# A change to a kernel

A Trainium2 kernel in raw Bass. Each change is traced through the code before it is run; then its result is given, and at the end why.

## The inputs

The reference program's inputs, by name, type and shape:

~~~text
L0_attn_dense: float32 [32, 256, 128]
L0_attn_adj_rows: int32 [16384]
L0_attn_adj_cols: int32 [16384]
L0_attn_adj_vals: float32 [16384]
L0_attn_wq: float32 [128, 32]
L0_attn_wk: float32 [128, 32]
L0_attn_wv_w: float32 [128, 128]
L0_attn_wv_b: float32 [128]
L0_attn_qkv_w: float32 [128, 1536]
L0_attn_out_w: float32 [512, 128]
L0_attn_out_b: float32 [128]
L0_attn_conv_w: float32 [8, 1, 33, 1]
L0_ffn_rhs: float32 [128, 128]
L1_attn_wq: float32 [128, 128]
L1_attn_bq: float32 [128]
L1_attn_wu: float32 [128, 128]
L1_attn_bu: float32 [128]
L1_ffn_router_w: float32 [128, 8]
L1_ffn_w0_kernel: float32 [8, 128, 688]
L1_ffn_w1_kernel: float32 [8, 128, 688]
L1_ffn_wo_kernel: float32 [8, 688, 128]
~~~

## The kernel

This version passes the check below. Parts that the changes do not touch are left out, as marked.

~~~python
from contextlib import ExitStack
import concourse.bass as bass
from concourse import mybir
F32 = mybir.dt.float32
BF16 = mybir.dt.bfloat16
I32 = mybir.dt.int32
ALU = mybir.AluOpType
ACT = mybir.ActivationFunctionType
AX = mybir.AxisListType
RMAX = bass.bass_isa.ReduceOp.max
RADD = bass.bass_isa.ReduceOp.add
P = 128
D = 128
NB, SEQ = 32, 256
# ... lines 15 to 17 left out
LEAD = 1
# ... lines 19 to 30 left out
E, CAP = 8, 256
# ... lines 32 to 36 left out
AH, AD = 16, 8
AB = SEQ // AH
CT = 256
CB = CT // AB
NC = TG * P // CT
ARENA = 22272
KR = 6 * AD
PB = 8
NPC = TG * P // (PB * AB)
QT = 4 * AB
NQ = 2 * NPC
QUAD = AH * QT
# ... lines 49 to 69 left out
def build(nc, ins, out):
    ctx = ExitStack()
    with ctx:
        def sb(name, shape, dt=F32):
            return ctx.enter_context(nc.sbuf_tensor(name, shape, dt))
        S = Sems(lambda name: ctx.enter_context(nc.semaphore(name)))
# ... lines 76 to 79 left out
        PS = ctx.enter_context(nc.psum_tensor("PS", [P, 8, 512], F32))
        TR = PS[:, 0:2, :].rearrange("p a (t d) -> p (a t) d", d=P)
        H = PS[:, 2:6, :]
        Y = PS[:, 6:8, :]
# ... lines 84 to 93 left out
        pick = sb("pick", [P, 2 * PB], BF16)
        join = sb("join", [P, AD], BF16)
# ... lines 96 to 127 left out
        mxl, sml, rcl = [carve_small((TG,)) for _ in range(3)]
        e18 = carve_small((2, TG))
        gate = [carve_small((2, TG)) for _ in range(2)]
        sel = carve_small((2, TG))
        keep = carve_small((2, TG))
        slot = carve_small((2, TG))
        scf = carve_small((2, TG))
        off = carve_small((2 * (TG + 1), E)).rearrange("p (k t) e -> p k t e", k=2)
        cnt1 = carve_small((E,))
        gidx = [sb("gidx%d" % p, [P, 2, TG], I32) for p in range(2)]
        sidx = [sb("sidx%d" % p, [P, 2, TG], I32) for p in range(2)]
        AR = sb("AR", [P, ARENA])
        class Arena:
            def __init__(self, start):
                self.at = start
            def take(self, shape, dt=F32):
                n = 1
                for v in shape:
                    n *= v
                words = n if dt != BF16 else (n + 1) // 2
                a = AR[:, self.at:self.at + words]
                self.at += words
                assert self.at <= ARENA, self.at
                if dt != F32:
                    a = a.bitcast(dt)
                if len(shape) == 2:
                    a = a.rearrange("p (a b) -> p a b", a=shape[0])
                if len(shape) == 3:
                    a = a.rearrange("p (a b c) -> p a b c", a=shape[0], b=shape[1])
                return a
        ar = Arena(0)
        KA = [ar.take((2, QUAD), BF16) for _ in range(DEPTH)]
        QA = [ar.take((2 * QUAD,), BF16) for _ in range(DEPTH)]
        VA = [ar.take((PB, 2, 32)) for _ in range(2)]
        QP = ar.take((NPC, 3, 2 * QT), BF16)
        EX = Arena(ar.at).take((8, 512))
        hid = [ar.take((HBLK, CAP)) for _ in range(2)]
        gl = [ar.take((512,)) for _ in range(2)]
        osb = ar.take((AH, CT // 4))
        mx = [ar.take((2, PB)) for _ in range(2)]
        mrest, mmid = ar.take((P,)), ar.take((P,), BF16)
        MP = [ar.take((P,), BF16) for _ in range(2)]
# ... lines 170 to 178 stand in the diff
        ohb = ar.take((2, TG * E), BF16)
        raw, lg, t64a, t64b, pos2 = (ar.take((TG, E)), ar.take((TG, E)), ar.take((TG, E)), ar.take((TG, E)),
                                     ar.take((2, TG, E)))
        oh = ar.take((2, TG, E))
        m_end = ar.at
        ar = Arena(0)
        wqkv = ar.take((3 * HEADS * DH,))
        wout = ar.take((4, D))
        qE = ar.take((WQK,))
        kE = ar.take((WQK,))
        wob = ar.take((D,))
        cw = ar.take((4, CONV_K))
        Wadj = ar.take((2, SEQ))
        mT = ar.take((NB * LM,))
        avg = ar.take((SEQ // LSEG // 2,))
        blk = ar.take((P,))
        hmask = ar.take((2, 512))
        ident2 = ar.take((2, P))
        b_keep = ar.at
        er, ecl, ev = ar.take((EC,), I32), ar.take((EC,), I32), ar.take((EC,))
        erf, ecf, evh, evm, evl, evt = [ar.take((EC,)) for _ in range(6)]
        evb = ar.take((EC,), BF16)
        iota = ar.take((SEQ,), BF16)
        iotai = ar.take((SEQ,), I32)
        ER = ar.take((DEEP, SEQ), BF16)
        EK = ar.take((DEEP, SEQ), BF16)
        EV = ar.take((DEEP, 3, SEQ), BF16)
        zrow = ar.take((SEQ,), BF16)
        xq = ar.take((TG, D))
        ar.at = b_keep
        dT0 = ar.take((SEQ,))
        qT0, kT0 = ar.take((4, SEQ)), ar.take((4, SEQ))
        v0 = ar.take((2, 512))
        vTp = ar.take((4, SEQ + 2 * PAD))
        S2 = ar.take((HEADS, 8, LM))
        QL = ar.take((NB * LM,))
        KL = ar.take((NB * LM,))
        p_start = ar.at
        ql0, kl0 = ar.take((4, LM)), ar.take((4, LM))
        XB, XBT, Z, ZT, PTs, U = [ar.take((2, P)) for _ in range(6)]
        bs = ar.take((220,))
        at3 = QL.rearrange("p (h k) -> p h k", h=4)[:, 0:2, :]
# ... lines 221 to 233 left out
        QD = dram("QD", (NPC, 3, P, 2 * QT), BF16)
        KD = dram("KD", (NQ, 3, P, QT), BF16)
        OD = dram("OD", (AD + 1, AH, TG * P))
# ... lines 237 to 246 left out
        for d in range(AD):
            flat.append((bqp[d * AH:(d + 1) * AH, 0:1],
                         ins["L1_attn_bq"].rearrange("(g d o) -> d g o", d=AD, o=1)[d]))
# ... lines 250 to 286 left out
        def ln_act(act, l, g, to=xn):
# ... lines 288 to 290 left out
            def rows(lo):
                if lo == 0:
                    hold(act, S["ln_sc"], l + 1)
# ... lines 294 to 298 left out
        SIDE2 = Y[:, 1, :]
# ... lines 300 to 312 left out
        def turn_act(act, u):
            def half(h):
                act.wait_ge(S["trx"], 2 * u + h + 1)
                act.copy(xnT[:, h * HT * P:(h + 1) * HT * P], SIDE).then_inc(S["xnT"], 1)
# ... lines 317 to 324 left out
        def q_dve(dve, n, g, l, rows, where):
            tmp, side, qT, qI = where
            ch = Chain(dve, S["q_ch"], n * Q_CH)
            def quant():
# ... lines 329 to 335 left out
                if where is ROUND_Q:
# ... lines 337 to 355 left out
        def q_pool(pool, n, where):
            tmp, _, _, qI = where
            hold(pool, S["q_t"], TG * (n + 1))
# ... lines 359 to 381 left out
        def lm_dve(dve, g):
            dve.wait_ge(S["lm_mm"], g + 1)
            dve.tensor_copy(mT[:, bass.ds(g * TG * NLT, TG * NLT)], Y[:, 1, 0:TG * NLT]).then_inc(S["lm_cp"], 1)
        def lm_pe(pe, g):
            pe.wait_ge(S["ln_xn"], TG * (ln2(g) + 1))
            pe.wait_ge(S["lm_cp"], LEAD + g)
            for t in range(TG):
                mm = pe.matmul(Y[:, 1, t * NLT:(t + 1) * NLT], xn[:, t, :], avg, start=True, stop=True)
# ... lines 390 to 439 left out
        def e_turn_act(act, n):
            def half(h):
                act.wait_ge(S["e_tr"], 2 * n + h + 1)
                act.copy(xnT2[:, h * HT * P:(h + 1) * HT * P], SIDE2).then_inc(S["e_xT"], 1)
# ... lines 444 to 542 left out
        def scatter_pool(pool, p, g, before):
            tab = table(p, g)
            hold(pool, S["m_idx%d" % tab], filled(p, g))
            if before is not None:
                for b in range(2):
                    hold(pool, S["m_ld%d" % b], 16 * E // 2 * (before + 1))
# ... lines 549 to 553 left out
        def gather_pool(pool, p, g, n, v):
            hold(pool, S["m_st"], LEAD + 16 * E * (n + 1))
            if not (isinstance(v, int) and v == 0):
                hold(pool, S["m_cmb"], v)
# ... lines 558 to 585 left out
        def experts_dve(dve, n, beside):
            for e in range(E):
                for hp in range(NHP):
                    i = e * NHP + hp
                    beside(i)
                    if n is None:
# ... lines 592 to 599 left out
        def experts_act(act, n, beside):
            def turned(e):
                if e == 0:
                    act.wait_ge(S["m_xt"], n + 1)
                act.copy(xeT[e % 2], PS[:, 0, 0:CAP]).then_inc(S["m_xeT"], 1)
            def across(e):
# ... lines 606 to 609 left out
                act.copy(yT, Y[:, 0, 0:CAP]).then_inc(S["m_yt"], 1)
            def store(p, e):
                if e >= E - 2:
                    act.wait_ge(S["m_yu"], 2 * n + e - (E - 2) + 1)
                act.wait_ge(S["m_st"], LEAD + 16 * (E * n + e))
                act.copy(ysb.rearrange("p a b -> p (a b)"), PS[:, 0, CAP:2 * CAP]).then_inc(S["m_ysb"], 1)
                act.wait_ge(S["m_ysb"], E * n + e + 1)
                act.dma_start(YE[p][e * CAP:(e + 1) * CAP, :].rearrange("(s p) d -> p s d", p=P),
                              ysb).then_inc(S["m_st"], 16)
            p = beside.p
            for e in range(E):
                for hp in range(NHP):
                    i = e * NHP + hp
                    beside(i)
                    if n is None:
# ... lines 625 to 641 left out
            if n is not None:
# ... lines 643 to 645 left out
        def experts_pe(pe, n, beside):
# ... lines 647 to 656 left out
            def second(e):
# ... lines 658 to 660 left out
                for b in range(HBLK):
                    rows = slice(0, P) if b + 1 < HBLK else T1
                    mm = pe.matmul(Y[:, 0, 0:CAP], WO[rows, e, b, :], hid[e % 2][rows, b, :],
# ... lines 664 to 675 left out
            for e in range(E):
                for hp in range(NHP):
                    i = e * NHP + hp
                    beside(i)
                    if n is None:
# ... lines 681 to 700 left out
                if n is not None and e >= 1:
                    second(e - 1)
            if n is not None:
# ... lines 704 to 715 left out
        def experts_open_sp(sp, p, g, n):
            if n is not None:
# ... lines 718 to 720 left out
        def experts_sp(sp, p, n, beside):
            for e in range(E):
                beside(e)
                if n is not None and e >= 2:
                    load_xe(sp, p, n, e)
        A_CH = 2 + NPC * 4 + 4
        NS = NC * CB
        def scored(i):
            return min(NS, i + PB + 6, PB + 2 * (i + 1))
# ... lines 730 to 734 left out
        KP = [tmp[:, 0:TG // 2, :], tmp[:, TG // 2:, :], osb]
        KP = [v.rearrange("p a b -> p (a b)")[:, 0:TG * P // 2].bitcast(BF16) for v in KP]
        def queries(c, b):
            return QA[c % DEPTH].rearrange("p (g b t) -> p b g t", g=AH, b=PB)[:, b]
# ... lines 739 to 743 left out
            ch.link(dve.tensor_copy(QP[:, :, 1, :], by_piece(r1)))
            dve.tensor_tensor(QP[:, :, 2, :], by_piece(r1), QP[:, :, 1, :], ALU.subtract).then_inc(S["a_qp"], 1)
        def afront_act(act, n):
            def half(h):
                act.wait_ge(S["a_q"], 2 * n + h + 1)
                sl = slice(h * 512, (h + 1) * 512)
                act.activation(qTf[:, sl], SIDE, ACT.Identity, bias=bqp[:, 0:1])
                act.activation(QP[:, h * NPC // 2:(h + 1) * NPC // 2, 0, :], by_piece(SIDE), ACT.Identity,
                               bias=bqp[:, 0:1]).then_inc(S["a_hi"], 1)
            return lambda: half(0), lambda: half(1)
        def afront_pe(pe, n, u):
            def half(h):
                if h == 0:
                    pe.wait_ge(S["xnT"], 2 * u + 2)
                else:
                    pe.wait_ge(S["a_hi"], 2 * n + 1)
                for k in range(2):
                    at = h * 512 + k * CT
                    mm = pe.matmul(SIDE[:, k * CT:(k + 1) * CT], wqT[:, :],
                                   xnT[:, at:at + CT].rearrange("p (j r t) -> p r j t", j=4, r=4),
                                   start=True, stop=True)
                mm.then_inc(S["a_q"], 1)
            return lambda: half(0), lambda: half(1)
        def load_kq(sp, n, c):
            kr = KD[2 * c:2 * c + 2].rearrange("q a (d g) t -> (a d) q (g t)", g=AH)
            qr = QD[c].rearrange("a (d g) t -> (a d) (g t)", g=AH)
            for lo, hi, a in ((0, 24, 0), (24, 40, 0), (40, 48, 0)):
                sp.dma_start(KA[c % DEPTH][lo:hi, :, :], kr[a:a + hi - lo, :, :]
                             ).then_inc(S["a_kq%d" % (c % DEPTH)], 16)
            for lo, hi, a in ((0, 8, 0), (8, 16, 0), (16, 24, 0), (24, 32, 8), (32, 40, 8), (40, 48, 16)):
                sp.dma_start(QA[c % DEPTH][lo:hi, :], qr[a:a + hi - lo, :]).then_inc(S["a_kq%d" % (c % DEPTH)], 16)
        def afront_sp(sp, n):
            sp.wait_ge(S["a_qp"], n + 1)
            sp.dma_start(QD.rearrange("c a p t -> p (c a) t"), QP.rearrange("p c a t -> p (c a) t")
                         ).then_inc(S["a_qd"], 16)
            sp.wait_ge(S["a_kp"], 3 * (n + 1))
            for a in range(3):
                sp.dma_start(KD[:, a].rearrange("q p t -> p q t"), KP[a].rearrange("p (q t) -> p q t", t=QT)
                             ).then_inc(S["a_qd"], 16)
            sp.wait_ge(S["a_qd"], 64 * (n + 1))
            for c in range(DEPTH):
                load_kq(sp, n, c)
        def afront_pool(pool, n):
            hold(pool, S["a_qp"], n + 1)
            if not isinstance(n, int) or n > 0:
                hold(pool, S["a_od"], 64 * NC * n)
            for a in range(3):
                for r in range(2):
                    o = KP[a].rearrange("p (c r x j) -> p r c x j", r=2, x=AB, j=4)[:, r]
                    i = QP[:, :, a, r * QT:(r + 1) * QT].rearrange("p c (j t) -> p c t j", j=4)
                    k = pool.tensor_copy(o, i)
# ... lines 795 to 803 stand in the diff
            R = 2 * PB
            def values(c):
                dve.wait_ge(S["a_vt"], NPC * n + c + 1)
                if c >= 2:
                    dve.wait_ge(S["a_slot"], NS * n + PB * (c - 1) + 3)
                dve.tensor_copy(VA[c % 2].rearrange("p b h w -> p (b h) w")[:, :, 0:AD],
                                side_bank(c).rearrange("p (b d) -> p b d", d=AD)).then_inc(S["a_va"], 1)
            def maxima(c, b):
                if PB * c + b < SEP:
                    dve.wait_ge(S["a_s1"], SEP * n + PB * c + b + 1)
                else:
                    dve.wait_ge(S["a_slot"], NS * n + slot_of(PB * c + b) + 1)
                if b == 0 and c >= 2:
                    dve.wait_ge(S["a_mxT"], NPC * n + c - 1)
                dve.tensor_reduce(mx[c % 2][:, :, b], score_bank(c, b).rearrange("p (h q) -> p h q", h=2), AX.X,
                                  ALU.max).then_inc(S["a_mx"], 1)
            def parts(c):
                dve.wait_ge(S["a_mxT"], NPC * n + c + 1)
                if c >= 2:
                    dve.wait_ge(S["a_slot"], PB * (NPC * n + c - 1))
                mt, hi = side_bank(c)[0:R, :], MP[c % 2][0:R, :]
                ch.link(dve.tensor_scalar(hi, mt, -1.0, None, ALU.mult))
                ch.link(dve.scalar_tensor_tensor(mrest[0:R, :], mt, -1.0, hi, ALU.mult, ALU.subtract))
                ch.step(dve.tensor_copy(MP[c % 2][32:32 + R, :], mrest[0:R, :]))
                ch.link(dve.tensor_copy(mmid[0:R, :], mrest[0:R, :]))
                dve.tensor_tensor(MP[c % 2][64:64 + R, :], mrest[0:R, :], mmid[0:R, :],
                                  ALU.subtract).then_inc(S["a_mp"], 1)
            if beside is None:
                return [lambda b=b: maxima(0, b) for b in range(PB)] + [lambda: parts(0), lambda: values(0)]
            done = PB
            for i in range(NS):
                c, li = divmod(i, PB)
                beside(i)
                if n is None:
                    continue
                for j in range(done, scored(i)):
                    maxima(j // PB, j % PB)
                done = scored(i)
                if c + 1 < NPC:
                    if li == 2:
# ... lines 844 to 859 stand in the diff
                if n is None:
                    continue
                act.wait_ge(S["a_slot"], NS * n + i + 1)
                act.activation(EX[:, li, :], H[:, 2 + i % 2, :], ACT.Exp, scale=A_SCALE).then_inc(S["a_ex"], 1)
                if i % 4 == 3 and i > 4:
                    out(i // 16 if i % 16 > 4 else i // 16 - 1, (i // 4 - 1) % 4)
            if n is not None:
                out(NC - 1, 3)
        def attend_pe(pe, n, beside, stored=None):
            def values(c):
                pe.wait_ge(S["a_mp"], NPC * n + max(c, 1))
                for b in range(PB):
                    for h in range(2):
                        j = b * 2 + h
                        mm = pe.matmul(side_bank(c)[:, j * AD:(j + 1) * AD], keys(c, 3 * AD, h, b),
                                       join[0:3 * AD, :], start=True, stop=True)
                mm.then_inc(S["a_vt"], 1)
            def scores(c, b):
# ... lines 878 to 884 stand in the diff
                    mm = pe.matmul(score_bank(c, b)[:, h * 256:(h + 1) * 256], keys(c, P, h, b),
                                   queries(c, b), start=True, stop=True)
                if PB * c + b < SEP:
                    mm.then_inc(S["a_s1"], 1)
            def maxima(c):
                pe.wait_ge(S["a_mx"], PB * (NPC * n + c + 1))
                if c >= 1:
                    pe.wait_ge(S["a_va"], NPC * n + c + 1)
                pe.transpose(side_bank(c)[0:2 * PB, :], mx[c % 2].rearrange("p a b -> p (a b)"),
                             ident[:, :]).then_inc(S["a_mxT"], 1)
            def shifted(i):
                c, b = divmod(i, PB)
                o = H[:, 2 + i % 2, :]
                if i >= 2:
                    pe.wait_ge(S["a_ex"], NS * n + i - 1)
                for h in range(2):
                    pe.matmul(o[:, h * 256:(h + 1) * 256], keys(c, P, h, b), queries(c, b), start=(h == 0),
                              stop=False, skip_group_check=True)
                if b == 0:
                    pe.wait_ge(S["a_mp"], NPC * n + c + 1)
                for q in range(2):
                    mm = pe.matmul(o.rearrange("p (h q t) -> p q h t", h=2, q=2)[:, q],
                                   pick[0:MROWS, q * PB + b:q * PB + b + 1].broadcast_to([MROWS, P]),
                                   MP[c % 2][0:MROWS, :].rearrange("p (o t) -> p o t", o=1).broadcast_to([MROWS, 2, P]),
                                   start=False, stop=True, skip_group_check=True)
                mm.then_inc(S["a_slot"], 1)
            def products(c, r):
                pe.wait_ge(S["a_ex"], PB * (NPC * n + c) + 4 * r + 4)
                if r == 0:
                    pe.wait_ge(S["a_va"], NPC * n + c + 1)
                if c >= 1:
# ... lines 916 to 922 stand in the diff
                if c == NPC - 1 and r == 1:
                    mm.then_inc(S["a_pv"], 1)
            if beside is None:
                return [lambda b=b: scores(0, b) for b in range(PB)] + [lambda: maxima(0), lambda: values(0)]
            done = PB
            for i in range(NS):
                c, li = divmod(i, PB)
                beside(i)
                if n is None:
                    continue
                for j in range(done, scored(i)):
                    scores(j // PB, j % PB)
                done = scored(i)
                shifted(i)
                if c + 1 < NPC:
                    if li == 2:
                        if c == 0:
                            pe.wait_ge(S["m_ysb"], stored)
                        values(c + 1)
                    if li == 5:
                        maxima(c + 1)
                if li == 5:
                    products(c, 0)
                if li == 1 and c >= 1:
                    products(c - 1, 1)
            if n is not None:
                products(NPC - 1, 1)
        def attend_sp(sp, n, beside):
            for c in range(NC):
                beside(c)
                if n is None:
                    continue
                for p in (2 * c, 2 * c + 1):
                    if p + DEPTH < NPC:
                        sp.wait_ge(S["a_slot"], PB * (NPC * n + p + 1))
                        load_kq(sp, n, p + DEPTH)
# ... lines 959 to 965 stand in the diff
            sp.dma_start(nf, OD[0:AD].rearrange("d g t -> (d g) t")).then_inc(S["a_num"], 16)
            for d in range(AD):
                sp.dma_start(xnT[d * AH:(d + 1) * AH, :], OD[AD]).then_inc(S["a_num"], 16)
        def atail_dve(dve, n, g, ch):
            def divide(q):
                sl = slice(q * 256, (q + 1) * 256)
                if q == 0:
                    dve.wait_ge(S["a_num"], 16 * 9 * (n + 1))
                ch.link(dve.reciprocal(xnT[:, sl], xnT[:, sl]))
                dve.tensor_tensor(nf[:, sl], nf[:, sl], xnT[:, sl], ALU.mult).then_inc(S["a_on"], 1)
            def bias():
                xg = X[:, bass.ds(g * TG, TG), :]
                dve.tensor_tensor(xg, xg, bu[:, :].rearrange("p (o d) -> p o d", o=1).broadcast_to([P, TG, D]),
                                  ALU.add).then_inc(S["a_bu"], 1)
            def add(h):
                dve.wait_ge(S["a_bu"], n + 1)
                dve.wait_ge(S["a_y"], 2 * n + h + 1)
                xg = X[:, bass.ds(g * TG + h * HT, HT), :]
                dve.tensor_tensor(xg, xg, side_tiles(), ALU.add).then_inc(S["a_add"], 1)
                if h == 1:
                    dve.wait_ge(S["a_add"], 2 * n + 2)
                    dve.nop().then_inc(S["x_done"], 1)
            return [lambda q=q: divide(q) for q in range(4)] + [lambda: add(0), lambda: add(1), bias]
        def atail_pe(pe, n):
            def half(h):
                pe.wait_ge(S["a_on"], 4 * n + 2 * h + 2)
                if h == 1:
                    pe.wait_ge(S["a_add"], 2 * n + 1)
                for t in range(HT):
                    u = h * HT + t
                    mm = pe.matmul(SIDE[:, t * P:(t + 1) * P], nf[:, u * P:(u + 1) * P], wuT[:, :],
                                   start=True, stop=True)
                mm.then_inc(S["a_y"], 1)
            return lambda: half(0), lambda: half(1)
        def hold(eng, sem, v):
            eng.wait_ge(sem, v)
            eng.sem_inc(S["held"], 1)
        B_STEPS = {
            "b_pe": [("t1", 1), ("qk", 1), ("v", 1), ("a3", 1), ("cs", 1), ("xt", 1), ("a3t", 1), ("a1", 1),
                     ("m3", 1), ("a1t", 1), ("wm", 1), ("o", 1), ("y", 1), ("et", 1), ("qe", 1), ("sc", 1)],
            "b_act": [("dT", 1), ("qT", 1), ("vT", 1), ("a3e", 2), ("ex2", 1), ("XBT", 1), ("a3T", 1),
                     ("a1e", 1), ("a1T", 1), ("qe0", 1), ("eal", 1)],
            "b_dve": [("kT", 1), ("v0", 1), ("nmx3", 1), ("sh", 1), ("sm", 1), ("cmx", 1), ("gm", 1),
                     ("a3n", 1), ("a1s0", 1), ("a1s", 1), ("a1n", 1), ("M3", 1), ("zinv", 1), ("Wm", 2),
                     ("oT", 1), ("enc", 1), ("eT", 1), ("ke0", 1), ("araw", 2), ("nam", 1)],
# ... lines 1011 to 1049 left out
        def b_pe(pe):
# ... lines 1051 to 1065 left out
            for u in range(2):
                mm = pe.matmul(Y[:, u, :], dT0[:, u * P:(u + 1) * P], wqkv[:, 1024:1536], start=True, stop=True)
# ... lines 1068 to 1094 left out
            for c in range(4):
                for j in range(2):
                    mm = pe.matmul(Y[32 * c:32 * c + 32, j, 0:SEQ], ql0[64 * j:64 * j + 64, c, :],
# ... lines 1098 to 1116 left out
            for u in range(2):
                for c in range(4):
                    for j in range(2):
                        mm = pe.matmul(Y[:, j, u * P + c * 32:u * P + c * 32 + 32],
# ... lines 1121 to 1171 left out
            for u in range(2):
                o = Y[:, 0, u * P:(u + 1) * P]
# ... lines 1174 to 1186 left out
            for u in range(2):
                mm = pe.matmul(Y[:, 1, u * SEQ:(u + 1) * SEQ], qe0[0:WQK, u * P:(u + 1) * P], ke0[0:WQK, :],
                               start=True, stop=True)
            mm.then_inc(B("sc")[0], 1)
        def b_act(act):
# ... lines 1192 to 1195 left out
            act.copy(dT0, PS[:, 0, 0:SEQ]).then_inc(B("dT")[0], 1)
# ... lines 1197 to 1201 left out
            act.copy(vTp[:, :, PAD:PAD + SEQ],
                     PS[:, 0:2, :].rearrange("p a (b n) -> p (a b) n", n=SEQ)).then_inc(B("vT")[0], 1)
            for c in range(4):
# ... lines 1205 to 1210 left out
                for i in range(4):
                    act.copy(S2[32 * i:32 * i + 32, 2 * c + 1, :, :],
# ... lines 1213 to 1215 left out
            for hg in range(2):
                act.activation(at3[:, hg, :], Y[:, hg, 0:SEQ], ACT.Exp, bias=nmx3[:, hg:hg + 1],
# ... lines 1218 to 1222 left out
            act.copy(XBT.rearrange("p a b -> p (a b)"), PS[:, 0, 0:2 * P]).then_inc(B("XBT")[0], 1)
            act.wait_ge(*B("a3t", 1))
            act.copy(at3T.rearrange("p a b -> p (a b)"), H[:, 0, :]).then_inc(B("a3T")[0], 1)
# ... lines 1226 to 1228 left out
            act.copy(at1T.rearrange("p a b -> p (a b)"), H[:, 0, :]).then_inc(B("a1T")[0], 1)
# ... lines 1230 to 1232 left out
            with act.Fori(0, PINV) as it:
                act.wait_ge(S["pv_p"], it + 1)
                act.copy(PTs.rearrange("p a b -> p (a b)"), H[:, 1, 0:2 * P]).then_inc(S["pv_pt"], 1)
# ... lines 1236 to 1238 left out
            act.copy(xg0[:, :, :].rearrange("p a b -> p (a b)"), Y[:, 0, 0:2 * P]).then_inc(S["xg0"], 1)
            act.wait_ge(*B("qe", 1))
            act.copy(qe0[0:WQK, :], H[0:WQK, 0, 0:SEQ]).then_inc(B("qe0")[0], 1)
# ... lines 1242 to 1244 left out
        def b_pool(pool):
# ... lines 1246 to 1249 left out
            hold(pool, *B("gm", 1))
            pool.partition_all_reduce(gall, gmx, P, RMAX).then_inc(B("gall")[0], 1)
            hold(pool, *B("araw", 2))
            pool.partition_all_reduce(amx, araw, P, RMAX).then_inc(B("amx")[0], 1)
            hold(pool, *B("eal", 1))
# ... lines 1255 to 1281 left out
        def edges_act(act, g, lo, hi):
            for j in range(lo, hi):
                q = j % DEEP
                hold(act, S["ed_v"], 3 * EG * g + 3 * j + 1)
# ... lines 1286 to 1288 left out
        def b_dve(dve):
# ... lines 1290 to 1299 left out
            dve.tensor_copy(v0, Y).then_inc(B("v0")[0], 1)
# ... lines 1301 to 1311 left out
            ch.link(dve.tensor_reduce(mx3, Y[:, :, 0:SEQ], AX.X, ALU.max))
# ... lines 1313 to 1335 left out
            y4 = Y[:, :, 0:SEQ].rearrange("p j (a k) -> p j a k", k=LM)
# ... lines 1337 to 1396 left out
            for u in range(2):
                dve.tensor_tensor_reduce(out=cacc[:, u, :], in0=Y[:, 1, u * SEQ:(u + 1) * SEQ], in1=Wadj[:, u, :],
# ... lines 1399 to 1410 left out
        EXPERTS = (("m0", 0), ("m1", -2))
# ... lines 1412 to 1414 left out
        class Round:
            def __init__(self, i, r=None):
                self.i, self.r = i, r
            def has(self, d):
                return self.r is not None or 0 <= self.i + d < NG
            def g(self, d):
                return self.i + d if self.r is None else self.r + (self.i + d)
            def run(self, seq, kind, back=0):
                n = 0
                for j in range(FIRST, self.i - back + 1):
                    for name, d in seq:
                        if j == self.i - back and name == kind:
                            return n if self.r is None else self.r * len(seq) + n
                        n += 0 <= j + d < NG
            def heavy(self, kind, d):
                return self.run(EXPERTS, kind) if self.has(d) else None
        class Beside:
            def __init__(self, p=None):
                self.at, self.p = {}, p
            def __call__(self, slot):
                for f in self.at.get(slot, ()):
                    f()
            def put(self, *pairs):
                for slot, f in pairs:
                    self.at.setdefault(slot, []).append(f)
        FIRST_SCORES = [4 + 2 * b for b in range(PB + 2)]
        def hasten(R, heavy, light):
            if R.i != 0:
                return light
            for slot in sorted(light.at):
                heavy.put(*((slot * HP // NS, f) for f in light.at[slot]))
# ... lines 1446 to 1453 left out
        def r1_beside(R):
            if R.has(-2):
                return "m0" if R.r is not None or R.i < NG else "attention" if R.i == NG else "round before"
# ... lines 1457 to 1459 left out
        def round_dve(dve):
            def r1(R):
# ... lines 1462 to 1464 left out
                return [(0, lambda: hold(dve, S["x_done"], NG + R.run(UPDATES, "a", 1) + 1)),
                        (0, ln[0]), (1, ln[1]), (3, ln[2]), *zip((11, 14, 15, 16, 18, 19, 20, 21), rt)]
            def one(R):
# ... lines 1468 to 1470 left out
                if r1_beside(R) == "m0":
                    b.put(*r1(R))
                if R.has(-3):
                    cc = combine_dve(dve, 1, R.g(-3), R.run(SUMS, "c1"))
                    b.put((7, cc[0]), (8, cc[1]), (9, cc[2]), (10, cc[3]))
                n = R.g(-1) if R.has(-1) else None
                ch = None if n is None else Chain(dve, S["a_ch"], n * A_CH + 2)
                if n is not None:
                    b.put(*zip(FIRST_SCORES, attend_dve(dve, n, ch, None)))
                m0, b = b, Beside()
                if R.has(1):
# ... lines 1482 to 1484 left out
                    b.put((8, lambda: hold(dve, S["x_done"], NG + R.run(UPDATES, "q", 1) + 1)),
                          (8, lr[0]), (9, lr[1]), (11, lr[2]), *zip((26, 28, 36, 38, 41, 42, 44, 45), rt))
                b = hasten(R, m0, b)
                if R.has(0):
                    cc = combine_dve(dve, 0, R.g(0), R.run(SUMS, "c0"))
                    b.put((32, cc[0]), (33, cc[1]), (34, cc[2]), (35, cc[3]))
                if r1_beside(R) == "attention":
                    b.put(*r1(R))
# ... lines 1493 to 1495 left out
                if R.has(-1):
                    ta = atail_dve(dve, n, n, ch)
                    b.put((2, ta[6]), (4, ta[0]), (4, ta[1]), (5, ta[2]), (5, ta[3]), (7, ta[4]), (9, ta[5]))
                if R.has(2):
# ... lines 1500 to 1504 left out
                    b.put((0, le[0]), (1, le[1]), (2, le[2]), (9, ee[0]), (10, ee[1]), (12, ee[2]), (13, ee[3]),
                          (13, lambda: hold(dve, S["x_done"], NG + R.run(UPDATES, "e") + 1)),
                          (13, lq_[0]), (14, lq_[1]), (15, lq_[2]), (18, qq[0]), (20, qq[1]), (21, qq[2]), (22, qq[3]))
                if R.has(0):
                    g = R.g(0)
                    la = ln_dve(dve, L_MAIN + R.run(NORMS, "a"), g)
                    b.put((3, lambda: hold(dve, S["x_done"], NG + R.run(UPDATES, "c0") + 1)),
                          (3, la[0]), (4, la[1]), (6, la[2]),
                          (19, lambda: afront_dve(dve, g, Chain(dve, S["a_ch"], g * A_CH))))
                if R.i == NG:
                    b.put(*((late(slot), f) for slot, f in r1(NEXT)))
                experts_dve(dve, R.heavy("m1", -2), b)
                if n is not None:
                    assert ch.k == A_CH - 2
            rounds(dve, one)
        def round_act(act):
            def r1(R):
                g = R.g(-2)
                ln = ln_act(act, L_MAIN + R.run(NORMS, "r1"), g)
                tr = turn_act(act, R.run(TURNS, "r1"))
                return [(2, ln[0]), *zip((4, 4, 5, 5), ln[1:]), (7, tr[0]), (9, tr[1]),
                        (12, lambda: route_act(act, R.run(ROUTES, "r1")))]
            def one(R):
                if R.i == 0:
                    act.wait_ge(S["a_ones"], ONES)
                b = Beside(0)
                if r1_beside(R) == "m0":
                    b.put(*r1(R))
                m0, b = b, Beside()
                if R.has(1):
                    g = R.g(1)
                    lr = ln_act(act, L_MAIN + R.run(NORMS, "r0"), g)
                    t0 = turn_act(act, R.run(TURNS, "r0"))
                    b.put((10, lr[0]))
                    if R.has(-2):
                        b.put((16, lambda: hold(act, S["m_scatter1"], 256 * (R.g(-2) + 1))))
                    elif R.i == 0:
                        b.put((16, lambda: hold(act, S["m_scatter0"], 256)))
                    b.put(*zip((16, 17, 18, 19), lr[1:]), (21, t0[0]), (23, t0[1]),
                          (27, lambda: route_act(act, R.run(ROUTES, "r0"))))
                b = hasten(R, m0, b)
                if r1_beside(R) == "attention":
# ... lines 1547 to 1553 stand in the diff
                    la = ln_act(act, L_MAIN + R.run(NORMS, "a"), g)
                    ta = turn_act(act, R.run(TURNS, "a"))
                    fa = afront_act(act, g)
                    b.put((5, la[0]))
                    if R.has(1):
                        b.put((7, lambda: hold(act, S["m_scatter0"], 256 * (R.g(1) + 1))))
                    b.put(*zip((7, 7, 8, 8), la[1:]), (12, ta[0]), (14, ta[1]), (15, fa[0]), (18, fa[1]))
                if R.has(2):
                    ge = R.g(2)
                    le = ln_act(act, L_MAIN + R.run(NORMS, "e"), ge, xn2)
                    lq_ = ln_act(act, L_MAIN + R.run(NORMS, "q"), ge, xn2)
                    te = e_turn_act(act, ge)
                    ee = e_act(act, ge)
                    if R.has(0):
                        b.put((6, lambda: hold(act, S["m_cmb"], R.run(SUMS, "c0") + 1)))
                    b.put((1, le[0]), *zip((3, 3, 4, 4), le[1:]), (6, te[0]), (7, te[1]),
                          (10, ee[0]), (11, ee[1]), (11, ee[2]), (14, lq_[0]),
                          (16, lambda: act.wait_ge(S["e_fin"], ge + 1)), *zip((16, 16, 17, 17), lq_[1:]))
                if R.i == NG:
                    b.put((late(4), lambda: hold(act, S["m_scatter1"], 256 * (NG - 1))))
                    b.put(*((late(slot), f) for slot, f in r1(NEXT)))
                experts_act(act, R.heavy("m1", -2), b)
            rounds(act, one)
        def round_pe(pe):
            def r1(R):
                u = R.run(TURNS, "r1")
                tr = turn_pe(pe, L_MAIN + R.run(NORMS, "r1"), u)
                rt = route_pe(pe, u, R.run(ROUTES, "r1"))
                return [(6, tr[0]), (8, tr[1]), (10, rt[0]), (17, rt[1])]
            def one(R):
                b = Beside()
                if r1_beside(R) == "m0":
                    b.put(*r1(R))
                n = R.g(-1) if R.has(-1) else None
                if n is not None:
                    if R.has(1):
                        b.put((FIRST_SCORES[0], lambda: pe.wait_ge(S["x_done"], NG + R.run(UPDATES, "q", 1) + 1)))
                    b.put(*zip(FIRST_SCORES, attend_pe(pe, n, None)))
                m0, b = b, Beside()
                if R.has(1):
                    g = R.g(1)
                    t0 = turn_pe(pe, L_MAIN + R.run(NORMS, "r0"), R.run(TURNS, "r0"))
                    rt = route_pe(pe, R.run(TURNS, "r0"), R.run(ROUTES, "r0"))
                    b.put((20, t0[0]), (22, t0[1]), (24, rt[0]), (40, rt[1]))
                b = hasten(R, m0, b)
                if r1_beside(R) == "attention":
                    b.put(*r1(R))
                experts_pe(pe, R.heavy("m0", 0), m0)
                attend_pe(pe, n, b, E * R.run(EXPERTS, "m1"))
                b = Beside()
                if R.has(-1):
                    ta = atail_pe(pe, n)
                    b.put((6, ta[0]), (8, ta[1]))
                if R.has(2):
# ... lines 1608 to 1611 left out
                    b.put((5, te[0]), (6, te[1]), (8, ee[0]), (9, ee[1]), (20, qq[0]), (21, qq[1]), (22, qq[2]))
                if R.has(0):
# ... lines 1614 to 1616 left out
                    if R.has(-1):
                        b.put((11, lambda: pe.wait_ge(S["a_add"], 2 * n + 2)))
                    b.put((11, tr[0]), (13, tr[1]), (15, fa[0]), (17, fa[1]))
                if n is not None and R.has(-2):
                    pe.wait_ge(S["a_osb"], 4 * NC * (n + 1))
                if R.i == NG:
                    b.put(*((late(slot), f) for slot, f in r1(NEXT)))
                experts_pe(pe, R.heavy("m1", -2), b)
            rounds(pe, one)
        ONES = 4 * DEPTH + 2 * 3
        def ones_pool(pool):
# ... lines 1628 to 1634 left out
            for k in range(2):
                ch.link(pool.memset(VA[k], 0.0))
                ch.link(pool.memset(VA[k][:, :, :, AD:AD + 1], 1.0))
                ch.link(pool.memset(MP[k], 0.0))
            assert ch.k == ONES
        def round_pool(pool):
            def one(R):
                def settled():
                    if R.has(1):
                        hold(pool, S["x_done"], NG + R.run(UPDATES, "q", 1) + 1)
                if R.has(-2) and R.i == NG + 1:
                    scatter_pool(pool, 1, R.g(-2), R.run(EXPERTS, "m1", 1))
                if R.has(-3):
                    settled()
                    gather_pool(pool, 1, R.g(-3), R.run(EXPERTS, "m1", 1), R.run(SUMS, "c1"))
                if R.has(-2) and R.i != NG + 1:
                    scatter_pool(pool, 1, R.g(-2), R.run(EXPERTS, "m1", 1) if R.has(-3) else None)
                if R.has(0) and R.i != 0:
                    settled()
                    gather_pool(pool, 0, R.g(0), R.run(EXPERTS, "m0"), R.run(SUMS, "c0"))
                if R.has(1):
                    scatter_pool(pool, 0, R.g(1), R.run(EXPERTS, "m0") if R.has(0) else None)
# ... lines 1657 to 1666 left out
        def round_sp(sp):
            def one(R):
                b = Beside()
                if R.has(-3):
# ... lines 1671 to 1675 left out
                    b.put((5, store))
                experts_sp(sp, 0, R.heavy("m0", 0), b)
                b = Beside()
                if R.has(-2):
                    b.put((NC - 1 if R.i == NG else 1, lambda: experts_open_sp(sp, 1, R.g(-2), R.heavy("m1", -2))))
                attend_sp(sp, R.g(-1) if R.has(-1) else None, b)
                b = Beside()
                if R.has(-1):
                    b.put((3, lambda: atail_sp(sp, R.g(-1))))
                experts_sp(sp, 1, R.heavy("m1", -2), b)
                if R.has(1):
                    experts_open_sp(sp, 0, R.g(1), R.run(EXPERTS, "m0", -1))
# ... lines 1688 to 1694 left out
        def _(sp):
            for name in ("x_load", "lm_cp", "m_st"):
                sp.sem_inc(S[name], LEAD)
            sp.sem_inc(S["ed_mm"], DEEP)
            with sp.Fori(0, NG) as g:
                sp.wait_ge(S["x_load"], LEAD + 16 * g)
# ... lines 1701 to 1712 left out
        def _(pool):
# ... lines 1714 to 1752 left out
            ch.step(pool.tensor_tensor(pick[0:MROWS, :], identb[0:MROWS, 0:2 * PB], identb[0:MROWS, 32:32 + 2 * PB],
                                       ALU.add))
            ch.link(pool.tensor_tensor(join[0:3 * AD, :], identb[0:3 * AD, 0:AD], identb[0:3 * AD, AD:2 * AD],
                                       ALU.add))
            ch.step(pool.tensor_tensor(pick[0:MROWS, :], pick[0:MROWS, :], identb[0:MROWS, 64:64 + 2 * PB], ALU.add))
            ch.link(pool.tensor_tensor(join[0:3 * AD, :], join[0:3 * AD, :], identb[0:3 * AD, 2 * AD:3 * AD],
# ... lines 1759 to 1768 left out
            pool.tensor_copy(tmp[:, 7, :].rearrange("p (d g) -> p d g", g=AH),
                             tmp[:, 2, :].rearrange("p (g d) -> p d g", g=AH)).then_inc(S["w_pm"], 1)
# ... lines 1771 to 1775 left out
        def _(act):
# ... lines 1777 to 1784 left out
            act.copy(wqT[:, :].rearrange("p (d g) -> p d g", g=AH),
                     TR[:, 0, :].rearrange("p (g d) -> p d g", g=AH)).then_inc(S["w_cp"], 1)
            act.copy(wuT[:, :], TR[:, 1, :]).then_inc(S["w_cp"], 1)
# ... lines 1788 to 1790 left out
            def first_act(g):
# ... lines 1792 to 1796 left out
                if not last:
                    hold(act, S["q_t"], TG * (g + 1))
# ... lines 1799 to 1804 left out
                hold(act, S["lm_cp"], LEAD + g)
# ... lines 1806 to 1815 left out
        def _(dve):
# ... lines 1817 to 1831 left out
            dve.tensor_copy(qrhs[:, :], Y[:, 0, 0:64].bitcast(BF16)).then_inc(S["r_cp"], 1)
            dve.tensor_copy(RS[:, :], Y[:, 1, 0:P]).then_inc(S["r_cp"], 1)
# ... lines 1834 to 1836 left out
            dve.wait_ge(S["x_load"], LEAD + 16)
            for part in ln_dve(dve, 0, 0):
                part()
            def first_dve(g):
# ... lines 1841 to 1845 left out
                if not last:
                    hold(dve, S["x_load"], LEAD + 16 * (g + 2))
# ... lines 1848 to 1860 left out
                hold(dve, S["x_done"], g + 1)
# ... lines 1862 to 1874 left out
        def _(pe):
# ... lines 1876 to 1883 left out
            pe.transpose(Y[:, 0, 0:64].bitcast(BF16), tmp[:, 4, 0:64].bitcast(BF16), identb[:, :])
            pe.matmul(Y[:, 1, 0:P], tmp[:, 6, :], tmp[:, 5, :], start=True, stop=True).then_inc(S["r_tr"], 1)
# ... lines 1886 to 1922 left out
~~~

## The check

Each version is built for the chip and then run in the instruction-level simulator with its race detector on. The run must end, and the outputs must be finite and agree with the reference within bounds. A version can fail by a data race, a semaphore race, a deadlock, NaN or inf, wrong values, a read of memory that it has not written, or a refusal by the build. The simulator fills memory that was never written with NaN and refuses most reads of bytes that still belong to an earlier tile. The race detector takes semaphore waits and drains, with what follows from them, as order. Queue order serves between TensorE's matmuls and transposes, except in the row-tile case below; on another engine it does not order a compute instruction's write after an earlier compute instruction's read, whatever the distance. It also counts as data races, when nothing orders them, two engines on one PSUM bank and 32-partition quadrant, reads included; two matmuls from different row tiles of one tiling mode into one bank and quadrant; and two Pool instructions in which different Q7 cores both read or both write the same 16 partitions, the cores being counted from each operand's start partition. A wait on an engine's compute instruction covers its earlier compute instructions. Most reads of SBUF or PSUM bytes last written under another tensor's name are refused, padding included.

## Change 1, to the kernel above

~~~diff
--- before.py
+++ after.py
@@ -170,9 +170,11 @@
         qTf = tmp[:, :, :].rearrange("p a b -> p (a b)")
         r1 = xn[:, :, :].rearrange("p a b -> p (a b)")
         xe = [ar.take((2, D)) for _ in range(2)]
+        sums = Arena(ar.at).take((AH, CT // 4))
         xeT = [ar.take((CAP,)) for _ in range(2)]
         ysb = ar.take((2, D))
         yT = ar.take((CAP,))
+        OS = (sums, osb)
         yg = ar.take((2, TG, D))
         xn2 = ar.take((TG, D))
         tmp2, xnT2 = yg[:, 0], yg[:, 1].rearrange("p t d -> p (t d)")
@@ -795,9 +797,11 @@
                     if r == 1:
                         k.then_inc(S["a_kp"], 1)
         def score_bank(c, b):
-            if c >= 1:
-                return H[:, b % 2, :]
-            return Y[:, 1, :]
+            if c == 0:
+                return Y[:, 1, :]
+            return (H[:, 0, :], H[:, 1, :], Y[:, 1, :])[(PB * (c - 1) + b) % 3]
+        def sum_bank(r):
+            return Y[:, 0, r % 2 * 256:(r % 2 + 1) * 256].rearrange("p (g t) -> p g t", g=AH)
         def side_bank(c):
             return Y[:, 1, 0:P] if c == 0 else PS[:, 0, 0:P]
         def attend_dve(dve, n, ch, beside):
@@ -844,16 +848,18 @@
                         values(c + 1)
                     if li == 6:
                         parts(c + 1)
-        def attend_act(act, n, beside):
+        def attend_act(act, n, beside, stored=None):
             def out(c, r):
                 if 4 * c + r + 1 < NQ:
                     act.wait_ge(S["a_slot"], NS * n + 4 * (4 * c + r) + 7)
                 else:
                     act.wait_ge(S["a_pv"], n + 1)
-                if r == 0 and c >= 1:
-                    act.wait_ge(S["a_od"], 64 * (NC * n + c))
-                act.copy(osb[:, :, r * AB:(r + 1) * AB],
-                         Y[:, r % 2, 0:256].rearrange("p (g t) -> p g t", g=AH)).then_inc(S["a_osb"], 1)
+                if r == 0 and c == 0:
+                    act.wait_ge(S["m_st"], stored)
+                if r == 0 and c >= 2:
+                    act.wait_ge(S["a_od"], 64 * (NC * n + c - 1))
+                act.copy(OS[c % 2][:, :, r * AB:(r + 1) * AB],
+                         sum_bank(r)).then_inc(S["a_osb"], 1)
             for i in range(NS):
                 c, li = divmod(i, PB)
                 beside(i)
@@ -878,7 +884,7 @@
                 if b == 0:
                     pe.wait_ge(S["a_kq%d" % (c % DEPTH)], 16 * 9 * (NPC // DEPTH * n + c // DEPTH + 1))
                 if c >= 1:
-                    pe.wait_ge(S["a_mx"], PB * (NPC * n + c) + b - 1)
+                    pe.wait_ge(S["a_mx"], PB * (NPC * n + c) + b - 2)
                 elif b >= 1:
                     pe.wait_ge(S["a_mx"], PB * NPC * n + b)
                 for h in range(2):
@@ -916,7 +922,7 @@
                     pe.wait_ge(S["a_osb"], 2 * (NPC * n + c) + r - 1)
                 for h in range(2):
                     for j in range(4):
-                        mm = pe.matmul(Y[32 * j:32 * j + 32, r, 0:256], VA[c % 2][:, 4 * r + j, h, :],
+                        mm = pe.matmul(Y[32 * j:32 * j + 32, 0, r * 256:(r + 1) * 256], VA[c % 2][:, 4 * r + j, h, :],
                                        EX[:, 4 * r + j, h * 256:(h + 1) * 256],
                                        start=(h == 0), stop=(h == 1), skip_group_check=True,
                                        tile_position=(0, 32 * j))
@@ -959,7 +965,7 @@
                 sp.wait_ge(S["a_osb"], 4 * (NC * n + c + 1))
                 for j in range(4):
                     sp.dma_start(OD[:, :, c * CT + j * 64:c * CT + (j + 1) * 64],
-                                 osb[32 * j:32 * j + AD + 1, :, :]).then_inc(S["a_od"], 16)
+                                 OS[c % 2][32 * j:32 * j + AD + 1, :, :]).then_inc(S["a_od"], 16)
         nf = tmp[:, :, :].rearrange("p a b -> p (a b)")
         def atail_sp(sp, n):
             sp.wait_ge(S["a_od"], 64 * NC * (n + 1))
@@ -1547,7 +1553,7 @@
                     b.put(*r1(R))
                 experts_act(act, R.heavy("m0", 0), m0)
                 n = R.g(-1) if R.has(-1) else None
-                attend_act(act, n, b)
+                attend_act(act, n, b, LEAD + 16 * E * R.run(EXPERTS, "m1"))
                 b = Beside(1)
                 if R.has(0):
                     g = R.g(0)
~~~

### Trace

1. Hunks in the diff's order.
- Arena: `sums` is laid at `ar.at` without advancing it, over `xeT`, `ysb`, `yT`; `OS = (sums, osb)`.
- `score_bank`: for c >= 1 the scores rotate over `H[:, 0]`, `H[:, 1]`, `Y[:, 1]` (PSUM banks 2, 3, 7). New `sum_bank(r)` is a half of `Y[:, 0]` (bank 6).
- `attend_act`: new argument `stored`; a wait on `m_st` at c = 0; the `a_od` wait starts at c = 2 with a lag of one more; the copy goes `sum_bank(r)` to `OS[c % 2]`.
- `scores`: the `a_mx` wait drops by one.
- `products`: the output moves from `Y[.., r, 0:256]` to `Y[.., 0, r*256:(r+1)*256]`.
- `attend_sp`: the DMA source is `OS[c % 2]`.
- `round_act`: passes `LEAD + 16 * E * R.run(EXPERTS, "m1")`.

2. Geometry of `sums`. `AH` = 16 and `CT // 4` = 64, so it is 1024 words. `xeT` is 2 x 256, `ysb` 2 x 128, `yT` 256: 1024 words in all, so the overlay ends exactly where `yT` ends. It takes no new arena space, and the shape agrees with `osb`. The bytes all carry the name `AR`, so the read-under-another-name rule is not touched.

3. Does writing `sums` at c = 0 meet live expert data? `xeT`, `ysb`, `yT` belong to the experts of m0. `act.wait_ge(S["m_st"], stored)` waits for every store counted before m1, so the last `ysb` has been read by its DMA. That store follows `back` for the last expert, which uses `yT`, and the first matmuls, which use `xeT`. This start closes.

4. The other end of the overlay. `NPC` = TG*128/128 = TG and `NC` = TG/2; with `TG` 8 that gives `NC` 4, and chunks 0 and 2 use `sums`. The last `a_od` wait on ACT is at c = 3: 64*(NC*n+2), covering chunks 0 and 1. The DMA of chunk 2 out of `sums` has no printed ACT wait before m1's `act.copy(xeT[e % 2], ...)`, which waits only on `m_xt`. A left-out line could order it; this stays as a possible race.

5. Score rotation on its own. Score j = 8c+b, for c >= 1, uses the bank of j-3 once three have gone by. The wait is `PB * (NPC * n + c) + b - 2`, that is j-2 maxima, so maximum j-3 is done. j = 8: 6, bank 2; j = 10: 8, bank 7, where the scores of c = 0 lived, and maximum 7 is counted; j = 11: 9, so maximum 8 is done for bank 2. Against scores alone the wait is exact.

6. Bank 7 also holds `side_bank(0)`, `Y[:, 1, 0:P]`. Is its last reader done before score 10? The reader is the DVE's `values(0)`, which runs after `maxima(0, 7)` and `parts(0)` and increments `a_va`. On PE, `values(0)` is issued, then at i = 0 `scored(0)` = min(NS, 14, 10) = 10 gives scores 8 and 9, then `shifted(0)` waits `a_mp` for `parts(0)` only. At i = 1 score 10 waits for `a_mx` of 8, met by `maxima(0, 7)`, which is before the `a_va` copy. In ordinary rounds m0's expert waits after slot 22 may order the two; those lines are left out. In round NG, `R.has(0)` is false, so m0 runs with n None: the loop only calls `beside`. The r1 items for PE there sit at slots 6, 8, 10, 17, past slot 1. So nothing printed stands between the DVE read of bank 7 and the write of score 10. This is a data race in that round.

7. Bank 6 next: are the two halves safe with ACT reading one while PE writes the other? Number the products g = 2c + r. `products(c, 0)` is issued at i = 8c+5 and `products(c, 1)` at 8c+9, so product g comes at i = 4g+5, after `shifted(4g+5)`. ACT runs `out` for number q at i = 4q+7, after the `EX` activation of that i.

8. First trip, with n's base left off. Product 0 at i = 5. Out 0 runs on ACT at i = 7, after activation 7, and its own wait is for `a_slot` 7: shifted(6), issued after product 0. So the read follows its own write. Product 1 is at PE i = 9. Its waits: `a_ex` >= 4*1+4 = 8, which is activation 7; the `a_osb` wait stands under `if c >= 1:` and is skipped for c = 0. `shifted(9)` waits `a_ex` >= 8, again activation 7. ACT's order is activation 7, then out 0, then activation 8. So the count 8 is reached before out 0 has run.

9. Could another PE wait cover out 0? The scores issued up to i = 9 wait on `a_mx`, which DVE raises after `a_s1` or `a_slot`; neither comes from ACT. `values(1)` at i = 2 waits `m_ysb` and `a_mp`, and `maxima(1)` at i = 5 waits `a_mx` and `a_va`: all earlier than, or unrelated to, out 0. `shifted(8)` needs `a_ex` 7. Nothing printed reaches out 0.

10. A middle trip. Product 5 (c = 2, r = 1) at i = 25 waits `a_ex` >= 24, and `a_osb` >= 2*2+1-1 = 4, which is out 3. Out 4 on ACT runs at i = 23, after activation 23 (count 24), and gives `a_osb` 5. So PE may write columns 256:512 of bank 6 while ACT reads columns 0:256. The last product, g = 2*NPC-1, has the same lag of one, though it comes after the loop. The lag fitted two banks, where g-1 sat in the other bank; with both halves in one bank the accesses meet in bank and quadrant.

11. Which rule applies? The Trainium skill's PSUM page states that a TensorE write and a ScalarE read on one bank and 32-partition quadrant collide even on disjoint columns. `products` writes `Y[32 * j:32 * j + 32, 0, ...]` for j 0 to 3, all four quadrants, and `act.copy(OS[c % 2]..., sum_bank(r))` reads all partitions. The check counts this as a data race.

12. Remaining places. `start=(h == 0)` clears the written bits of a whole bank x quadrant, but each group of two matmuls closes its quadrant's columns first: h is the outer loop and j selects the quadrant, and a finished half keeps its data when only bits are cleared. The values stay right. ACT reading PSUM into SBUF, and the DMA reading SBUF, are legal operands. The `m_st` count looks satisfiable, since the stores of m0 are issued by ACT earlier.

13. Weighing. The bank 6 collision holds in every attention round, from product 1 against out 0, with no wait on ACT's copy in any schedule. The bank 7 overwrite of round NG and the late read of `sums` come later. No fault of another kind is seen before it. The forecast is a data race, a PSUM bank conflict between PE's `products` and ACT's `out`.

Verdict before the run: it fails with a data race (chance of passing: 4 in 100).

### Result

The version failed with a data race.

~~~text
PsumBankConflict: PSUM bank conflict (core 0): PE WRITE(PS) and the earlier Activation READ(PS) both use PSUM bank 6, partitions 0-31, and nothing orders them: the earlier instruction is Activation instruction #743 and engine PE is only synchronized with Activation instructions through #742.
Prior Instruction I-3874 : ACT TensorCopy wait:S[m_st]>=257 out=[dt.float32@AR_set+16736:[[22272, 128], [64, 16], [1, 16]]] in=[dt.float32@PS_set+3072:[[4096, 128], [1, 256]]]  update:S[a_osb]++1
Current Instruction I-15871 :  PE Matmult wait:S[a_ex]>=8 out=[dt.float32@PS_set+3328:[[4096, 32], [1, 256]]] in=[dt.float32@AR_set+12800:[[22272, 128], [1, 256]], dt.float32@AR_set+8448:[[22272, 128], [1, 32]]] start_tensor_calc=True stop_tensor_calc=False tile_size=(128, 32) tile_position=(0, 0) 
~~~

## Trying a fix

Steps 7 to 11 found this: `products(0, 1)`, with `S["a_ex"]` at 8, writes bank 6 beside the `m_st` 257 copy, Activation #743; PE is synchronized only through #742. Product g needs `a_osb` at g. Steps 6 and 4 need `a_va` before score 10 and chunk 2's DMA before m1. The lagged `a_od` wait also mixes two chunks' increments.

~~~diff
--- before.py
+++ after.py
@@ -857,6 +857,6 @@
                 if r == 0 and c == 0:
                     act.wait_ge(S["m_st"], stored)
-                if r == 0 and c >= 2:
-                    act.wait_ge(S["a_od"], 64 * (NC * n + c - 1))
+                if r == 3 and c >= 1:
+                    act.wait_ge(S["a_od"], 64 * (NC * n + c))
                 act.copy(OS[c % 2][:, :, r * AB:(r + 1) * AB],
                          sum_bank(r)).then_inc(S["a_osb"], 1)
@@ -886,4 +886,6 @@
                 if c >= 1:
                     pe.wait_ge(S["a_mx"], PB * (NPC * n + c) + b - 2)
+                    if c == 1 and b == 2:
+                        pe.wait_ge(S["a_va"], NPC * n + 1)
                 elif b >= 1:
                     pe.wait_ge(S["a_mx"], PB * NPC * n + b)
@@ -919,6 +921,6 @@
                 if r == 0:
                     pe.wait_ge(S["a_va"], NPC * n + c + 1)
-                if c >= 1:
-                    pe.wait_ge(S["a_osb"], 2 * (NPC * n + c) + r - 1)
+                if c >= 1 or r == 1:
+                    pe.wait_ge(S["a_osb"], 2 * (NPC * n + c) + r)
                 for h in range(2):
                     for j in range(4):
~~~

Copy g-1 is issued at ACT step 4g+3 and needs only PE step 4g+2, so product g can wait for it. The `a_od` wait before copy 3 of chunk c precedes that chunk's DMAs, so no later increment mixes in; it frees the other buffer, and at c = 3 frees `sums` before m1. `values(0)` needs nothing from score 10. No circular wait appears in printed lines; a left-out user of bank 7 or of the overlay remains the main risk. Chance of passing: 82 in 100.

The patched version passed the check.

The run confirms that the four changes together pass (the patched version was not run on a chip); none was tested alone. The try's "needs only PE step 4g+2" holds for the copy's own `a_slot` wait alone: the copy stands behind activation 4g+3, which needs PE step 4g+3, still ahead of product g. The patch cures the printed race. It gives up the overlap of a product with the copy before it, and that of a chunk's last copy with the previous chunk's DMAs. The two halves of bank 6, the three score banks and both sum buffers stay.

## Why change 1 failed

The deciding rule, in the check and in the Trainium skill's PSUM page, is bank and quadrant, not address. Before the change a lag of one copy was enough, because r = 0 and r = 1 had banks of their own. The page's measurements of TensorE writes against ScalarE reads gave an error and wrong data, disjoint columns included, so a chip would be harmed when the two overlap in time (not run).

The trace in hindsight. The forecast was right. Step 8 decided it, and step 11 gave the rule.

Step 4 is false at "covering chunks 0 and 1": when ACT waits for 64*(NC*n+2) at c = 3, chunk 2's four DMAs may already be in flight on the same `a_od`. Up to 192 can arrive against a wait of 128, and chunk 2's increments are ordered after neither the wait nor those it counts. The wait at c = 2 mixes the increments of chunks 0 and 1 in the same way. The trace thus missed a semaphore race.

The doubts of steps 4 and 6 are not settled by the message. The patched version guards both, with the moved `a_od` wait and an `a_va` wait before score 10, but neither fault was run alone, and both steps rested partly on left-out lines.

To carry over. When two ping-pong PSUM outputs are packed into one bank and share a 32-partition quadrant, recount every producer's wait on the evacuating engine: unless something else orders the two, a lag that allowed one outstanding read from the other bank must shrink by one, including at guarded first trips such as `if c >= 1:`.
